# A change to a kernel

A Trainium2 kernel in raw Bass. Each change is traced through the code before it is run; then its result is given, and at the end why.

## The inputs

From the reference program:

~~~python
kernel_name = 'mk_dlrm_tower_d1_rec_r8_8ad175'
~~~

The reference program's inputs, by name, type and shape:

~~~text
dense_ctx: float32 [1024, 16]
ids: int32 [1024, 39]
tbl_0: float32 [12500, 16]
tbl_1: float32 [125000, 16]
tbl_2: float32 [125000, 16]
tbl_3: float32 [1250, 16]
tbl_4: float32 [1250, 16]
tbl_5: float32 [1250, 16]
tbl_6: float32 [1250, 16]
tbl_7: float32 [1250, 16]
tbl_8: float32 [12500, 16]
tbl_9: float32 [125000, 16]
tbl_10: float32 [12500, 16]
tbl_11: float32 [12500, 16]
tbl_12: float32 [1250, 16]
tbl_13: float32 [1000, 16]
tbl_14: float32 [1250, 16]
tbl_15: float32 [12500, 16]
tbl_16: float32 [12500, 16]
tbl_17: float32 [125000, 16]
tbl_18: float32 [125000, 16]
tbl_19: float32 [125000, 16]
tbl_20: float32 [1000, 16]
tbl_21: float32 [1000, 16]
tbl_22: float32 [125000, 16]
tbl_23: float32 [1250, 16]
tbl_24: float32 [125000, 16]
tbl_25: float32 [1000, 16]
tbl_26: float32 [12500, 16]
tbl_27: float32 [125000, 16]
tbl_28: float32 [125000, 16]
tbl_29: float32 [125000, 16]
tbl_30: float32 [125000, 16]
tbl_31: float32 [1250, 16]
tbl_32: float32 [1250, 16]
tbl_33: float32 [1250, 16]
tbl_34: float32 [1000, 16]
tbl_35: float32 [1250, 16]
tbl_36: float32 [1250, 16]
tbl_37: float32 [125000, 16]
tbl_38: float32 [125000, 16]
W_top1: float32 [400, 512]
b_top1: float32 [512]
W_top2: float32 [512, 256]
b_top2: float32 [256]
W_top3: float32 [256, 1]
L0_rec_f0: float32 [1521, 128]
L0_rec_f1: float32 [4992, 128]
L0_rec_f2: float32 [4992, 128]
~~~

## The kernel

This version passes the check below. Parts that the changes do not touch are left out, as marked.

~~~python
from contextlib import ExitStack
import concourse.bass as bass
from concourse import mybir
F32 = mybir.dt.float32
F32R = mybir.dt.float32r
I32 = mybir.dt.int32
ALU = mybir.AluOpType
ACT = mybir.ActivationFunctionType
AX = mybir.AxisListType
P = 128
B, NF, D = 1024, 39, 16
M = 128
BT = B // P
QG = 4
GB = P // QG
GN = GB * D
JT = GN // P
TB = P // D
TPB = QG * JT
NG = QG * BT
NT = TPB * BT
FC = NF + 1
SHIFTS = NF // 2 + 1
BLK = P // NF
K0 = -(-SHIFTS // BLK)
K0_ROWS = [NF * sum(k + K0 * j < SHIFTS for j in range(BLK)) for k in range(K0)]
SEL = BLK * NF
SEQ = SEL + K0 - 1
ROW_PARTS = [(0, NF), (NF, NF), (2 * NF, NF), (SEL, SEQ - SEL)]
RING = 3
CH = 10
CH_F = [range(4 * c, min(4 * c + 4, NF)) for c in range(CH)]
UNITS = CH // 2
UB = 3
SCALED_UNITS = (0, 2, 4)
SCALED = tuple(c for c in range(CH) if c // 2 in SCALED_UNITS)
NSC = len(SCALED)
SUM_SLOT = 3
R0, FUSE2, FUSE3, R1, JOIN, FUSE6, FUSE7, MERGE, R2 = 1, 2, 6, 10, 11, 12, 16, 20, 21
NST = 21
FREED = {0: R0, 1: R0, 2: FUSE2 + 3, 3: FUSE3 + 3, 4: R1, 5: R1, 6: FUSE6 + 3, 7: FUSE7 + 3, 8: R2, 9: R2}
SLOTS = JT * CH
AT_SUM = [12 + 3 * k for k in range(K0)]
AT_G = 5
AT_X = 2
AT_SCALARS = SLOTS - 1
L2_PARTS = 3
L2_F = NF // L2_PARTS
L2_SLICES = [range(0, 4), range(4, 7), range(7, 10), range(10, 13)]
EARLY = 16
FIRST_EARLY = 4
AHEAD = 10
# ... lines 53 to 55 left out
        bt, q = divmod(g, QG)
# ... lines 57 to 68 left out
        bt, q = divmod(g, QG)
# ... lines 70 to 78 left out
def mlp_in_group(g):
    bt, q = divmod(g, QG)
    if q == 0 and bt >= 2:
        return bt - 2
    return BT - 2 if g == NG - 1 else None
def mlp_tile(g):
    return 0 if g % QG == 0 else 1
S_USE = small_bank_uses()
C_USE = sum_bank_uses()
X_BEFORE = {u: sum(v[0] == "x" and S_USE[v] < n for v in S_USE) for u, n in S_USE.items()}
S_BEFORE = {u: n - X_BEFORE[u] for u, n in S_USE.items()}
def gathers_in_tile(t):
    if t < TPB - AHEAD:
        n, tiles = NF - EARLY, TPB - AHEAD
        return 1, range(EARLY + n * t // tiles, EARLY + n * (t + 1) // tiles)
    step, u = divmod(t + AHEAD, TPB)
    u, tiles = u - 2, TPB - 2
    if step + 1 >= BT or u < 0:
        return None
    return step + 1, range(NF * u // tiles, NF * (u + 1) // tiles)
def build(nc, dense, ids, tables, w1, b1, w2, b2, w3, f0, f1, f2, out):
    ctx = ExitStack()
    with ctx:
        def sb(name, shape, dt=F32):
            return ctx.enter_context(nc.sbuf_tensor(name, shape, dt))
        def ps(name, cols=512):
            return ctx.enter_context(nc.psum_tensor(name, [P, cols], F32))
        def sem(name):
            return ctx.enter_context(nc.semaphore(name))
        f1_high = sb("f1_high", [P, NF, M], F32R)
        f1_low = sb("f1_low", [P, NF, M], F32R)
        f2_sb = sb("f2_sb", [P, NF, M])
        f0_sum = sb("f0_sum", [SEL, K0, M])
        w1_sb = sb("w1_sb", [P, 3, 512])
        w1_dense = sb("w1_dense", [D, 512])
        w2_sb = sb("w2_sb", [P, 4, 256])
        w3_sb = sb("w3_sb", [P, 2])
        b1_sb = sb("b1_sb", [P, 4])
        b2_sb = sb("b2_sb", [P, 2])
# ... lines 118 to 120 left out
        rows = sb("rows", [P, NF * D])
        rows_seq = sb("rows_seq", [P, D, SEQ])
        x_seq = sb("x_seq", [SEQ, 2, P, D])
        base = sb("base", [SEL, 2, GN])
        shifted = sb("shifted", [SEL, K0 - 1, GN])
        pairs = sb("pairs", [SEL, RING, GN])
        cur0_high = sb("cur0_high", [P, 2, GN], F32R)
        cur0_low = sb("cur0_low", [P, 2, GN], F32R)
        x_col = sb("x_col", [P, QG, JT, FC])
        sum_a = sb("sum_a", [P, 2, M])
        sum_b = sb("sum_b", [P, 2, M])
        part = sb("part", [P, 2, M])
        cur1 = sb("cur1", [P, 2, M])
        x_block = sb("x_block", [P, 2, JT, TB * FC])
        G = sb("G", [P, 2 * FC * P])
        f1_raw = G[:, 0:NF * M]
        f0_mirror = G[0:SEL, FC * P:FC * P + K0 * M].rearrange("p (k m) -> p k m", m=M)
        dense_sb = G[:, FC * P + K0 * M:FC * P + K0 * M + BT * D].rearrange("p (t c) -> p t c", t=BT)
        z0, z2 = sb("z0", [P, 3 * P]), sb("z2", [P, P])
        z_dense = sb("z_dense", [D, B])
        h1 = sb("h1", [P, 4, P])
        h2 = sb("h2", [P, 2, P])
        y = sb("y", [1, B])
        Y = ps("Y", 2 * UB * 512)
        S = ps("S")
        C = ps("C")
        ids_in = sem("ids_in")
        gathered = sem("gathered")
        consts_made, block_ready, ones_set = sem("consts_made"), sem("block_ready"), sem("ones_set")
        mirror_zero, f0_in, f0_ready = sem("mirror_zero"), sem("f0_in"), sem("f0_ready")
        f1_in, f1_high_ready, f1_ready = [sem(f"f1_in{i}") for i in range(3)], sem("f1_high_ready"), sem("f1_ready")
        f2_in, dense_in, mlp_in = sem("f2_in"), sem("dense_in"), sem("mlp_in")
        dense_filled, dense_read = sem("dense_filled"), sem("dense_read")
        first_filled, first_read, rest_read = sem("first_filled"), sem("first_read"), sem("rest_read")
        first_rows, rows_taken, x_read = sem("first_rows"), sem("rows_taken"), sem("x_read")
        based = [sem("based_even"), sem("based_odd")]
        copied = [sem(f"copied{k}") for k in range(1, K0)]
        pool_copied = sem("pool_copied")
        first_pairs, pairs_ready = sem("first_pairs"), sem("pairs_ready")
        cur0_summed, cur0_high_ready, cur0_ready = sem("cur0_summed"), sem("cur0_high_ready"), sem("cur0_ready")
        c_read = sem("c_read")
        y_filled, scaled, acc_steps = sem("y_filled"), sem("scaled"), sem("acc_steps")
        s_filled, s_read, block_made = sem("s_filled"), sem("s_read"), sem("block_made")
        l2_filled = sem("l2_filled")
        m1_filled, m2_filled, m3_filled, y_ready = sem("m1_filled"), sem("m2_filled"), sem("m3_filled"), sem("y_ready")
        t1_filled, t1_read, t2_filled, t2_read, t3_filled = (
            sem("t1_filled"), sem("t1_read"), sem("t2_filled"), sem("t2_read"), sem("t3_filled"))
        y_out = sem("y_out")
        f1_cuts = [13, 26, 39]
        def f0_pieces():
            for k in range(K0):
                for p0 in range(0, K0_ROWS[k], NF):
                    a = [(f - K0 * (p0 // NF)) % NF for f in range(NF)]
                    b = [(f + k) % NF for f in range(NF)]
                    for mirror in (False, True)[:1 + (b != a)]:
                        src = [NF * v + u if mirror else NF * u + v for u, v in zip(a, b)]
                        cuts = [0] + [f for f in range(1, NF) if src[f] - src[f - 1] != NF + 1] + [NF]
                        for lo, hi in zip(cuts, cuts[1:]):
                            yield mirror, k, p0 + lo, hi - lo, src[lo], NF + 1
        pieces = list(f0_pieces())
        def load_f0(eng, mirrored):
            for mirror, k, p0, n, first, step in pieces:
                if mirror == mirrored:
                    dst = (f0_mirror if mirror else f0_sum)[p0:p0 + n, k, :]
                    eng.dma_start(dst, f0[first:first + step * (n - 1) + 1:step, :]).then_inc(f0_in, 16)
        def bank(t, c):
            b = 2 * ((UNITS * t + c // 2) % UB) + c % 2
            return Y[:, 512 * b:512 * (b + 1)]
        def unit(t, u):
            b = 2 * ((UNITS * t + u) % UB)
            return Y[:, 512 * b:512 * (b + 2)].rearrange("p (s m) -> p m s", m=M)
        def x_cols(bt, q):
            return x_seq[:, bt % 2, :, :].rearrange("p b d -> p (b d)")[:, GN * q:GN * (q + 1)]
        def g_half(bt):
            return G[:, (bt % 2) * (FC * P):(bt % 2 + 1) * (FC * P)].rearrange("p (f b) -> p f b", b=P)
        by_dim = rows[:].rearrange("p (f d) -> p d f", d=D)
        def row_part(lo, n):
            return rows_seq[:, :, lo:lo + n], by_dim[:, :, 0:n]
        def base_copy(eng, g, j):
            off = -K0 * j % NF
            eng.dma_start(base[j * NF:(j + 1) * NF, g % 2, :], x_cols(*divmod(g, QG))[off:off + NF, :])\
               .then_inc(based[g % 2], 16)
        POOL_COPIES = (5, 6)
        def shift_copy(eng, g, k):
            done = pool_copied if g == 0 and k in POOL_COPIES else copied[k - 1]
            cols = x_cols(*divmod(g, QG))
            r = K0_ROWS[k]
            eng.dma_start(shifted[0:r, k - 1, :], cols[k:k + r, :]).then_inc(done, 16)
        blk = ctx.enter_context(nc.Block())
        @blk.sync
        def _(sp):
            sp.dma_start(ids_sb[:], ids.rearrange("(t p) f -> p t f", p=P)).then_inc(ids_in, 16)
            load_f0(sp, False)
            sp.wait_ge(first_read, 4)
            for j in (0, 1):
                base_copy(sp, 0, j)
            for k in (2, 4):
                shift_copy(sp, 0, k)
            for g in range(1, NG):
                bt, q = divmod(g, QG)
                if bt == 0:
                    sp.wait_ge(rest_read, 4)
                elif q == 0:
                    sp.wait_ge(x_read, JT * bt)
                if g >= 3:
                    sp.wait_ge(pairs_ready, K0 * (g - 2))
                elif g == 2:
                    sp.wait_ge(first_pairs, K0)
                for j in range(BLK):
                    base_copy(sp, g, j)
                for k in range(1, K0):
                    if g >= 2:
                        sp.wait_ge(pairs_ready, K0 * (g - 2) + k + 1)
                    else:
                        sp.wait_ge(first_pairs, k + 1)
                    shift_copy(sp, g, k)
                if g == 1:
                    sp.dma_start(f2_sb[:], f2.rearrange("(f g) m -> g f m", g=M)).then_inc(f2_in, 16)
                    sp.dma_start(w1_sb[:], w1[0:3 * P, :].rearrange("(k p) n -> p k n", p=P)).then_inc(mlp_in, 16)
                    sp.dma_start(w1_dense[:], w1[3 * P:3 * P + D, :]).then_inc(mlp_in, 16)
                    sp.dma_start(w2_sb[:], w2.rearrange("(k p) n -> p k n", p=P)).then_inc(mlp_in, 16)
                    sp.dma_start(b1_sb[:], b1.rearrange("(m p) -> p m", p=P),
                                 allow_slow_non_contiguous=True).then_inc(mlp_in, 16)
                    sp.dma_start(b2_sb[:], b2.rearrange("(m p) -> p m", p=P),
                                 allow_slow_non_contiguous=True).then_inc(mlp_in, 16)
                    sp.dma_start(w3_sb[:], w3.rearrange("(k p) o -> p (k o)", p=P),
                                 allow_slow_non_contiguous=True).then_inc(mlp_in, 16)
            sp.wait_ge(c_read, C_USE["mlp", BT - 2, 2] + 1)
            sp.dma_start(out[0:B - P, :].rearrange("b o -> o b"), y[:, 0:B - P]).then_inc(y_out, 16)
            sp.wait_ge(y_ready, 1)
            sp.dma_start(out[B - P:B, :].rearrange("b o -> o b"), y[:, B - P:B]).then_inc(y_out, 16)
            sp.wait_ge(y_out, 32)
        @blk.gpsimd
        def _(pool):
            pool.memset(ident[:], 0.0).then_inc(consts_made, 1)
            pool.memset(block[:], 1.0).then_inc(consts_made, 1)
            pool.wait_ge(consts_made, 2)
            pool.affine_select(out=ident[:], in_=ident[:], compare_op=ALU.not_equal, fill=1.0, base=0,
                               pattern=[[-1, P]], channel_multiplier=1).then_inc(consts_made, 1)
            pool.affine_select(out=block[:], in_=block[:], compare_op=ALU.is_ge, fill=0.0, base=0,
                               pattern=[[-D, TB]], channel_multiplier=1).then_inc(block_ready, 1)
            pool.wait_ge(block_ready, 1)
            pool.affine_select(out=block[:], in_=block[:], compare_op=ALU.is_ge, fill=0.0, base=D - 1,
                               pattern=[[D, TB]], channel_multiplier=-1).then_inc(block_ready, 1)
            def gather(bt, fs):
                for f in fs:
                    pool.indirect_dma_start(
                        out=rows[:, f * D:(f + 1) * D], out_offset=None, in_=tables[f],
                        in_offset=bass.IndirectOffsetOnAxis(ap=ids_sb[:, bt, f:f + 1], axis=0),
                    ).then_inc(gathered, 16)
            def take_rows(bt, j):
                if j == 0:
                    pool.wait_ge(gathered, 16 * NF * (bt + 1))
                    if bt > 1:
                        pool.wait_ge(s_filled, S_USE["x", bt - 1, JT - 1] + 1)
                    else:
                        pool.wait_ge(first_filled, 4)
                lo, n = ROW_PARTS[j]
                pool.tensor_copy(*row_part(lo, n)).then_inc(rows_taken, 1)
            def spread(g):
                bt, q = divmod(g, QG)
                pool.wait_ge(s_read, S_BEFORE["scalars", g] + 1)
                if g >= 2:
                    pool.wait_ge(s_filled, S_USE["G", JT * (g - 1) - 1] + 1)
                for j in range(JT):
                    ins = pool.tensor_tensor(
                        x_block[:, q % 2, j, :].rearrange("p (b f) -> p b f", b=TB),
                        x_col[:, q, j, :].unsqueeze(1).broadcast_to([P, TB, FC]),
                        block[:].unsqueeze(2).broadcast_to([P, TB, FC]), ALU.mult)
                ins.then_inc(block_made, 1)
            def pair(g, k):
                z = K0 * g + k
                r = K0_ROWS[k]
                pool.wait_ge(cur0_summed, z - RING + 1)
                if k == 0:
                    pool.wait_ge(based[g % 2], 16 * BLK * (g // 2 + 1))
                    shift = x_cols(*divmod(g, QG))[0:r, :]
                else:
                    pool.wait_ge(copied[k - 1], 16 * (g if k in POOL_COPIES else g + 1))
                    shift = shifted[0:r, k - 1, :]
                pool.tensor_tensor(pairs[0:r, z % RING, :], shift, base[0:r, g % 2, :], ALU.mult)\
                    .then_inc(pairs_ready, 1)
            pool.wait_ge(ids_in, 16)
            gather(0, range(NF))
            pool.wait_ge(gathered, 16 * NF)
            pool.tensor_copy(*row_part(2 * NF, NF)).then_inc(first_rows, 1)
            pool.wait_ge(first_rows, 4)
            gather(1, range(FIRST_EARLY))
            pool.wait_ge(first_read, 4)
            for k in POOL_COPIES:
                shift_copy(pool, 0, k)
            gather(1, range(FIRST_EARLY, EARLY))
            pool.wait_ge(ones_set, 1)
            pool.wait_ge(block_ready, 2)
            spread(0)
            for g in range(NG):
                bt, q = divmod(g, QG)
                for j in range(JT):
                    t = JT * g + j
                    now = gathers_in_tile(t)
                    fs = list(now[1]) if now else []
                    if now and now[0] > 1 and now[1][0] == 0:
                        pool.wait_ge(rows_taken, len(ROW_PARTS) * (now[0] - 1))
                    if q == 1 and j >= 2 and bt + 1 < BT:
                        for part in ((0, 1), (2, 3))[j - 2]:
                            take_rows(bt + 1, part)
                    ks = ((0, 1, 2), (3, 4), (5, 6), ())[j] if g + 1 < NG else ()
                    for i in range(max(len(ks), len(fs))):
                        if i < len(ks):
                            pair(g + 1, ks[i])
                        if i < len(fs):
                            gather(now[0], fs[i:i + 1])
                    if j == JT - 1 and g + 1 < NG:
                        spread(g + 1)
        @blk.scalar
        def _(act):
            lo = 0
            for i, hi in enumerate(f1_cuts):
                act.dma_start(f1_raw[:, lo * M:hi * M].rearrange("p (f m) -> p f m", m=M),
                              f1.rearrange("(f g) m -> g f m", g=M)[:, lo:hi, :]).then_inc(f1_in[i], 16)
                lo = hi
            act.dma_start(dense_sb, dense.rearrange("(t p) c -> p t c", p=P)).then_inc(dense_in, 16)
            lo = 0
            for i, hi in enumerate(f1_cuts):
                act.wait_ge(f1_in[i], 16)
                act.activation(f1_high[:, lo:hi, :].rearrange("p f m -> p (f m)"), f1_raw[:, lo * M:hi * M],
                               ACT.Copy).then_inc(f1_high_ready, 1)
                lo = hi
            load_f0(act, True)
            for h in range(2):
                act.wait_ge(dense_filled, h + 1)
                act.activation(z_dense[:, h * 512:(h + 1) * 512], Y[0:D, (4 + h) * 512:(5 + h) * 512],
                               ACT.Copy).then_inc(dense_read, 1)
            act.wait_ge(gathered, 16 * NF)
            act.activation(*row_part(0, NF), ACT.Copy).then_inc(first_rows, 1)
            for i in (0, 2):
                act.wait_ge(first_filled, i + 1)
                act.activation(x_seq[:, 0, 0:GB, 4 * i:4 * i + 4],
                               Y[0:SEQ, 512 * i:512 * (i + 1)].rearrange("p (d b) -> p b d", d=4)[:, 0:GB, :],
                               ACT.Copy).then_inc(first_read, 1)
            act.wait_ge(first_read, 4)
            base_copy(act, 0, 2)
            for k in (1, 3):
                shift_copy(act, 0, k)
            for i in range(4):
                act.activation(x_seq[:, 0, GB:P, 4 * i:4 * i + 4],
                               Y[0:SEQ, 512 * i:512 * (i + 1)].rearrange("p (d b) -> p b d", d=4)[:, GB:P, :],
                               ACT.Copy).then_inc(rest_read, 1)
            def read_transposes(bt, i):
                act.wait_ge(s_filled, S_USE["x", bt, i] + 1)
                act.activation(x_seq[:, bt % 2, :, 4 * i:4 * i + 4],
                               S[0:SEQ, :].rearrange("p (d b) -> p b d", d=4), ACT.Copy).then_inc(x_read, 1)
            def read_scalars(g):
                act.wait_ge(s_filled, S_USE["scalars", g] + 1)
                act.activation(x_col[:, g % QG, :, 0:NF],
                               S[:, 0:JT * 2 * NF].rearrange("p (j f) -> p j f", j=JT)[:, :, 0:NF],
                               ACT.Copy).then_inc(s_read, 1)
            def split_cur0(g):
                act.wait_ge(cur0_summed, K0 * (g + 1))
                act.activation(cur0_high[:, g % 2, :], C[:], ACT.Copy).then_inc(cur0_high_ready, 1)
            def read_g(t):
                act.wait_ge(s_filled, S_USE["G", t] + 1)
                b0 = TB * (t % TPB)
                act.activation(g_half(t // TPB)[:, :, b0:b0 + TB],
                               S[:, 0:TB * FC].rearrange("p (b f) -> p f b", b=TB),
                               ACT.Copy).then_inc(s_read, 1)
            def scale_chunk(t, c):
                act.wait_ge(y_filled, CH * t + c + 1)
                where = bank(t, c)
                for i, f in enumerate(CH_F[c]):
                    ins = act.activation(where[:, i * M:(i + 1) * M], where[:, i * M:(i + 1) * M], ACT.Copy,
                                         scale=x_col[:, t // JT % QG, t % JT, f:f + 1])
                ins.then_inc(scaled, 1)
            def relu1(bt, n):
                act.wait_ge(m1_filled, n)
                for m in range(4):
                    ins = act.activation(h1[:, m, :], C[:, m * P:(m + 1) * P], ACT.Relu, bias=b1_sb[:, m:m + 1])
                ins.then_inc(c_read, 1)
            def relu2(bt, n):
                act.wait_ge(m2_filled, n)
                for m in range(2):
                    ins = act.activation(h2[:, m, :], C[:, m * P:(m + 1) * P], ACT.Relu, bias=b2_sb[:, m:m + 1])
                ins.then_inc(c_read, 1)
            def read_y(bt, n):
                act.wait_ge(m3_filled, n)
                act.activation(y[:, bt * P:(bt + 1) * P], C[0:1, 0:P], ACT.Copy).then_inc(c_read, 1)
            read_scalars(0)
            read_scalars(1)
            split_cur0(0)
            for g in range(NG):
                bt, q = divmod(g, QG)
                mlp = mlp_in_group(g)
                if mlp == 0:
                    act.wait_ge(mlp_in, 96)
                for j in range(JT):
                    t = JT * g + j
                    with_mlp = mlp is not None and j == mlp_tile(g)
                    for c in range(CH):
                        if c in SCALED:
                            scale_chunk(t, c)
                        if c == 1:
                            if q == 2 and bt + 1 < BT:
                                read_transposes(bt + 1, j)
                            if j == JT - 1 and g + 1 < NG:
                                split_cur0(g + 1)
                            if with_mlp:
                                relu1(mlp, mlp + 1)
                        if c == AT_G:
                            if t:
                                read_g(t - 1)
                            if with_mlp:
                                relu2(mlp, mlp + 1)
                    if with_mlp:
                        read_y(mlp, mlp + 1)
                    if j == JT - 1 and g + 2 < NG:
                        read_scalars(g + 2)
            read_g(NT - 1)
            for m in range(4):
                act.wait_ge(t1_filled, m + 1)
                act.activation(h1[:, m, :], Y[:, (2 + m) * 512:(2 + m) * 512 + P], ACT.Relu,
                               bias=b1_sb[:, m:m + 1]).then_inc(t1_read, 1)
            for m in range(2):
                act.wait_ge(t2_filled, m + 1)
                act.activation(h2[:, m, :], Y[:, m * 512:m * 512 + P], ACT.Relu,
                               bias=b2_sb[:, m:m + 1]).then_inc(t2_read, 1)
            act.wait_ge(t3_filled, 1)
            act.activation(y[:, B - P:B], S[0:1, 0:P], ACT.Copy).then_inc(y_ready, 1)
        @blk.vector
        def _(dve):
            dve.memset(f0_mirror[0:NF, 0, :], 0.0).then_inc(mirror_zero, 1)
            dve.memset(x_col[:, :, :, NF:FC], 1.0).then_inc(ones_set, 1)
            dve.wait_ge(f0_in, 16 * len(pieces))
            dve.wait_ge(mirror_zero, 1)
            n = K0 - 1
            dve.tensor_tensor(f0_sum[:, 0:n, :], f0_sum[:, 0:n, :], f0_mirror[:, 0:n, :], ALU.add).then_inc(f0_ready, 1)
            r = K0_ROWS[n]
            dve.tensor_tensor(f0_sum[0:r, n, :], f0_sum[0:r, n, :], f0_mirror[0:r, n, :], ALU.add).then_inc(f0_ready, 1)
            dve.wait_ge(gathered, 16 * NF)
            dve.tensor_copy(*row_part(NF, NF)).then_inc(first_rows, 1)
            dve.tensor_copy(*row_part(SEL, SEQ - SEL)).then_inc(first_rows, 1)
            for i in (1, 3):
                dve.wait_ge(first_filled, i + 1)
                dve.tensor_copy(x_seq[:, 0, 0:GB, 4 * i:4 * i + 4],
# ... lines 464 to 466 left out
            for i, hi in enumerate(f1_cuts):
                dve.wait_ge(f1_high_ready, i + 1)
                dve.tensor_tensor(f1_low[:, lo:hi, :].rearrange("p f m -> p (f m)"), f1_raw[:, lo * M:hi * M],
                                  f1_high[:, lo:hi, :].rearrange("p f m -> p (f m)").bitcast(F32),
                                  ALU.subtract).then_inc(f1_ready, 1)
                lo = hi
            for k in range(K0):
                r = K0_ROWS[k]
                if k >= RING:
                    dve.wait_ge(cur0_summed, k - RING + 1)
                if k == 0:
                    dve.wait_ge(first_read, 4)
                    dve.wait_ge(based[0], 16 * BLK)
                    shift = x_cols(0, 0)[0:r, :]
                else:
                    if k in POOL_COPIES:
                        dve.wait_ge(pool_copied, 16 * len(POOL_COPIES))
                    else:
                        dve.wait_ge(copied[k - 1], 16)
                    shift = shifted[0:r, k - 1, :]
                dve.tensor_tensor(pairs[0:r, k % RING, :], shift, base[0:r, 0, :], ALU.mult).then_inc(first_pairs, 1)
            def split_cur0(g):
                dve.wait_ge(cur0_high_ready, g + 1)
                dve.tensor_tensor(cur0_low[:, g % 2, :], C[:], cur0_high[:, g % 2, :].bitcast(F32),
                                  ALU.subtract).then_inc(cur0_ready, 1)
                dve.tensor_reduce(z0[:, GB * g % (3 * P):GB * g % (3 * P) + GB],
                                  C[:].rearrange("p (b d) -> p b d", d=D), AX.X, ALU.add).then_inc(c_read, 1)
            def layer2_read(bt, part):
                z = z2[:]
                dve.wait_ge(l2_filled, L2_PARTS * bt + part + 1)
                if part == 0:
                    dve.tensor_copy(z, C[:, 0:P]).then_inc(c_read, 1)
                else:
                    dve.wait_ge(c_read, C_USE["l2", bt, part])
                    dve.tensor_tensor(z, C[:, 0:P], z, ALU.add).then_inc(c_read, 1)
            def fuse(t, c, first, starts):
                n0 = NST * t
                q, j = t // JT % QG, t % JT
                dve.wait_ge(y_filled, CH * t + c + 1)
                for i, f in enumerate(CH_F[c]):
                    acc = (sum_a, sum_b)[(i + starts) % 2][:, t % 2, :]
                    src = bank(t, c)[:, i * M:(i + 1) * M]
                    x = x_col[:, q, j, f:f + 1]
                    if c == 2 and i == 1:
                        dve.tensor_scalar(acc, src, x, None, ALU.mult).then_inc(acc_steps, 1)
                    else:
                        before = first + i - 2
                        if c == 2 and i == 0:
                            before = R0
                        if c == 6:
                            before = (FUSE3 + 3, JOIN)[i] if i < 2 else before
                        dve.wait_ge(acc_steps, n0 + before)
                        dve.scalar_tensor_tensor(acc, src, x, acc, ALU.mult, ALU.add).then_inc(acc_steps, 1)
            def tile(t, g, q, j):
                n0 = NST * t
                dve.wait_ge(scaled, NSC * t + 2)
                dve.tensor_reduce(sum_a[:, t % 2, :], unit(t, 0), AX.X, ALU.add).then_inc(acc_steps, 1)
                fuse(t, 2, FUSE2, 0)
                fuse(t, 3, FUSE3, 0)
                if j == 0 and q and g >= QG:
                    layer2_read(g // QG - 1, q - 1)
                if j == JT - 1 and g + 1 < NG:
                    split_cur0(g + 1)
                dve.wait_ge(scaled, NSC * t + 4)
                dve.tensor_reduce(part[:, t % 2, :], unit(t, 2), AX.X, ALU.add).then_inc(acc_steps, 1)
                dve.wait_ge(acc_steps, n0 + R1)
                dve.tensor_tensor(sum_a[:, t % 2, :], sum_a[:, t % 2, :], part[:, t % 2, :], ALU.add)\
                   .then_inc(acc_steps, 1)
                fuse(t, 6, FUSE6, 1)
                fuse(t, 7, FUSE7, 1)
                dve.wait_ge(scaled, NSC * t + 6)
                dve.wait_ge(acc_steps, n0 + FUSE7 + 3)
                dve.tensor_tensor(bank(t, 9)[:, SUM_SLOT * M:], sum_a[:, t % 2, :], sum_b[:, t % 2, :], ALU.add)\
                   .then_inc(acc_steps, 1)
                dve.wait_ge(acc_steps, n0 + MERGE)
                dve.tensor_reduce(cur1[:, t % 2, :], unit(t, 4), AX.X, ALU.add).then_inc(acc_steps, 1)
            split_cur0(0)
            for g in range(NG):
                for j in range(JT):
                    tile(JT * g + j, g, g % QG, j)
            dve.wait_ge(l2_filled, L2_PARTS * (BT - 1) + 1)
            dve.tensor_copy(z2[:], C[:, 0:P]).then_inc(c_read, 1)
        @blk.tensor
        def _(pe):
# ... lines 551 to 557 left out
            def s_free(use):
                if S_BEFORE[use]:
                    pe.wait_ge(s_read, S_BEFORE[use])
                if X_BEFORE[use]:
                    pe.wait_ge(x_read, X_BEFORE[use])
            def transposes(bt, i):
                s_free(("x", bt, i))
                pe.wait_ge(rows_taken, len(ROW_PARTS) * bt)
                for n in range(4):
                    ins = pe.transpose(S[0:SEQ, n * P:(n + 1) * P], rows_seq[:, 4 * i + n, :], ident[:])
                ins.then_inc(s_filled, 1)
            def scalars(g):
                bt, q = divmod(g, QG)
                s_free(("scalars", g))
                if g == 0:
                    pe.wait_ge(first_read, 4)
                elif g < QG:
                    pe.wait_ge(rest_read, 4)
                else:
                    pe.wait_ge(x_read, JT * bt)
                for j in range(JT):
                    ins = pe.transpose(S[:, j * 2 * NF:(j + 1) * 2 * NF],
                                       x_cols(bt, q)[0:2 * NF, j * P:(j + 1) * P], ident[0:2 * NF, 0:2 * NF])
                ins.then_inc(s_filled, 1)
            def cur0_sum(g, k):
                z = K0 * g + k
                if k == 0 and g:
                    pe.wait_ge(c_read, C_USE["sum", g])
                if g:
                    pe.wait_ge(pairs_ready, z - K0 + 1)
                else:
                    pe.wait_ge(first_pairs, k + 1)
                r = K0_ROWS[k]
                pe.matmul(C[:], f0_sum[0:r, k, :], pairs[0:r, z % RING, :],
                          start=k == 0, stop=k == K0 - 1).then_inc(cur0_summed, 1)
            def g_product(t):
                s_free(("G", t))
                pe.wait_ge(acc_steps, NST * (t + 1))
                if t % JT == 0:
                    pe.wait_ge(block_made, t // JT + 1)
                pe.matmul(S[:, 0:TB * FC], cur1[:, t % 2, :], x_block[:, t // JT % 2, t % JT, :],
                          start=True, stop=True).then_inc(s_filled, 1)
            def layer2(bt, fs, first, end):
                half = g_half(bt)
                for f in fs:
                    ins = pe.matmul(C[:, 0:P], f2_sb[:, f, :], half[:, f, :], start=f == first, stop=f == end - 1)
                if fs[-1] == end - 1:
                    ins.then_inc(l2_filled, 1)
            def mlp1(bt, ms):
                cols = slice(P * bt, P * (bt + 1))
                for m in ms:
                    w = slice(m * P, (m + 1) * P)
                    pe.matmul(C[:, w], w1_dense[:, w], z_dense[:, cols], start=True, stop=False)
                    pe.matmul(C[:, w], w1_sb[:, 0, w], z0[:, P * (bt % 3):P * (bt % 3 + 1)], start=False, stop=False)
                    pe.matmul(C[:, w], w1_sb[:, 1, w], g_half(bt)[:, NF, :], start=False, stop=False)
                    ins = pe.matmul(C[:, w], w1_sb[:, 2, w], z2[:], start=False, stop=True)
                if ms[-1] == 3:
                    ins.then_inc(m1_filled, 1)
            def mlp2(bt):
                for m in range(2):
                    for k in range(4):
                        ins = pe.matmul(C[:, m * P:(m + 1) * P], w2_sb[:, k, m * P:(m + 1) * P], h1[:, k, :],
                                        start=k == 0, stop=k == 3)
                ins.then_inc(m2_filled, 1)
            def mlp3(bt):
                for k in range(2):
                    ins = pe.matmul(C[0:1, 0:P], w3_sb[:, k:k + 1], h2[:, k, :], start=k == 0, stop=k == 1)
                ins.then_inc(m3_filled, 1)
            def chunk(t, c):
                v = UNITS * t + c // 2 - UB
                if v >= 0 and (c % 2 == 0 or v % UNITS not in SCALED_UNITS):
                    pe.wait_ge(acc_steps, NST * (v // UNITS) + FREED[2 * (v % UNITS) + c % 2])
                g, j = divmod(t, JT)
                lo, hi = CH_F[c][0], CH_F[c][-1] + 1
# ... lines 632 to 637 left out
                pe.matmul(where, ch, wl, start=False, stop=False)
                pe.matmul(where, cl, wh, start=False, stop=True).then_inc(y_filled, 1)
            pe.wait_ge(first_rows, 4)
            for i in range(4):
                for n in range(4):
                    ins = pe.transpose(Y[0:SEQ, 512 * i + n * P:512 * i + (n + 1) * P], rows_seq[:, 4 * i + n, :], ident[:])
                ins.then_inc(first_filled, 1)
            scalars(0)
            pe.wait_ge(f0_ready, 2)
            for k in range(K0):
                cur0_sum(0, k)
            scalars(1)
            pe.wait_ge(f1_ready, len(f1_cuts))
            pe.wait_ge(dense_read, 2)
            pe.wait_ge(rest_read, 4)
            for g in range(NG):
                bt, q = divmod(g, QG)
                mlp = mlp_in_group(g)
                for s in range(SLOTS):
# ... lines 657 to 664 left out
                    if q and bt and s < len(L2_SLICES):
                        if s == 0:
                            pe.wait_ge(s_read, S_BEFORE["G", TPB * bt - 1] + 1)
                            pe.wait_ge(c_read, C_USE["l2", bt - 1, q - 1])
                        layer2(bt - 1, [L2_F * (q - 1) + f for f in L2_SLICES[s]], L2_F * (q - 1), L2_F * q)
                    if mlp is not None and j == mlp_tile(g):
# ... lines 671 to 691 left out
            def tail1(m, w, z, start, stop):
                return pe.matmul(Y[:, (2 + m) * 512:(2 + m) * 512 + P], w[:, m * P:(m + 1) * P], z,
                                 start=start, stop=stop)
# ... lines 695 to 722 left out
_INS = (["dense_ctx", "ids"] + [f"tbl_{i}" for i in range(39)]
        + ["W_top1", "b_top1", "W_top2", "b_top2", "W_top3", "L0_rec_f0", "L0_rec_f1", "L0_rec_f2"])
def kernel(**inputs):
# ... lines 726 to 731 left out
    for name in _INS:
        a = _np.ascontiguousarray(inputs[name])
        arrays[f"in_{name}_dram"] = a
        args[name] = nc.dram_tensor(f"in_{name}_dram", a.shape, _mybir.dt.from_np(a.dtype), kind="ExternalInput").ap()
    out = nc.dram_tensor("out_0_dram", (B, 1), _mybir.dt.float32, kind="ExternalOutput").ap()
# ... lines 737 to 742 left out
~~~

## The check

Each version is built for the chip and then run in the instruction-level simulator with its race detector on. The run must end, and the outputs must be finite and agree with the reference within bounds. A version can fail by a data race, a semaphore race, a deadlock, NaN or inf, wrong values, a read of memory that it has not written, or a refusal by the build. The simulator fills memory that was never written with NaN and refuses most reads of bytes that still belong to an earlier tile.

## Change 1, to the kernel above

~~~diff
--- before.py
+++ after.py
@@ -27,7 +27,7 @@
 SEL = BLK * NF
 SEQ = SEL + K0 - 1
 ROW_PARTS = [(0, NF), (NF, NF), (2 * NF, NF), (SEL, SEQ - SEL)]
-RING = 3
+RING = 2
 CH = 10
 CH_F = [range(4 * c, min(4 * c + 4, NF)) for c in range(CH)]
 UNITS = CH // 2
@@ -40,7 +40,8 @@
 NST = 21
 FREED = {0: R0, 1: R0, 2: FUSE2 + 3, 3: FUSE3 + 3, 4: R1, 5: R1, 6: FUSE6 + 3, 7: FUSE7 + 3, 8: R2, 9: R2}
 SLOTS = JT * CH
-AT_SUM = [12 + 3 * k for k in range(K0)]
+AT_SUM = [12, 15, 19, 22, 26, 30, 34]
+AT_ROUND = {(0, 1): 0, (0, 5): 1, (0, 9): 2, (1, 5): 3, (1, 9): 4, (2, 5): 5, (2, 9): 6}
 AT_G = 5
 AT_X = 2
 AT_SCALARS = SLOTS - 1
@@ -108,7 +109,8 @@
         f1_high = sb("f1_high", [P, NF, M], F32R)
         f1_low = sb("f1_low", [P, NF, M], F32R)
         f2_sb = sb("f2_sb", [P, NF, M])
-        f0_sum = sb("f0_sum", [SEL, K0, M])
+        f0_sum = sb("f0_sum", [SEL, K0, M], F32R)
+        f0_low = sb("f0_low", [SEL, K0, M], F32R)
         w1_sb = sb("w1_sb", [P, 3, 512])
         w1_dense = sb("w1_dense", [D, 512])
         w2_sb = sb("w2_sb", [P, 4, 256])
@@ -124,23 +126,26 @@
         base = sb("base", [SEL, 2, GN])
         shifted = sb("shifted", [SEL, K0 - 1, GN])
         pairs = sb("pairs", [SEL, RING, GN])
+        pairs_high = sb("pairs_high", [SEL, RING, GN], F32R)
+        pairs_low = sb("pairs_low", [SEL, RING, GN], F32R)
         cur0_high = sb("cur0_high", [P, 2, GN], F32R)
         cur0_low = sb("cur0_low", [P, 2, GN], F32R)
         x_col = sb("x_col", [P, QG, JT, FC])
         sum_a = sb("sum_a", [P, 2, M])
         sum_b = sb("sum_b", [P, 2, M])
-        part = sb("part", [P, 2, M])
+        part = sb("part", [P, M])
         cur1 = sb("cur1", [P, 2, M])
         x_block = sb("x_block", [P, 2, JT, TB * FC])
         G = sb("G", [P, 2 * FC * P])
         f1_raw = G[:, 0:NF * M]
         f0_mirror = G[0:SEL, FC * P:FC * P + K0 * M].rearrange("p (k m) -> p k m", m=M)
-        dense_sb = G[:, FC * P + K0 * M:FC * P + K0 * M + BT * D].rearrange("p (t c) -> p t c", t=BT)
+        f0_direct = G[0:SEL, FC * P + K0 * M:FC * P + 2 * K0 * M].rearrange("p (k m) -> p k m", m=M)
+        dense_sb = G[:, FC * P + 2 * K0 * M:FC * P + 2 * K0 * M + BT * D].rearrange("p (t c) -> p t c", t=BT)
         z0, z2 = sb("z0", [P, 3 * P]), sb("z2", [P, P])
         z_dense = sb("z_dense", [D, B])
         h1 = sb("h1", [P, 4, P])
         h2 = sb("h2", [P, 2, P])
-        y = sb("y", [1, B])
+        y = sb("y", [1, 2, P])
         Y = ps("Y", 2 * UB * 512)
         S = ps("S")
         C = ps("C")
@@ -148,6 +153,7 @@
         gathered = sem("gathered")
         consts_made, block_ready, ones_set = sem("consts_made"), sem("block_ready"), sem("ones_set")
         mirror_zero, f0_in, f0_ready = sem("mirror_zero"), sem("f0_in"), sem("f0_ready")
+        f0_high_ready, f0_low_ready = sem("f0_high_ready"), sem("f0_low_ready")
         f1_in, f1_high_ready, f1_ready = [sem(f"f1_in{i}") for i in range(3)], sem("f1_high_ready"), sem("f1_ready")
         f2_in, dense_in, mlp_in = sem("f2_in"), sem("dense_in"), sem("mlp_in")
         dense_filled, dense_read = sem("dense_filled"), sem("dense_read")
@@ -157,6 +163,7 @@
         copied = [sem(f"copied{k}") for k in range(1, K0)]
         pool_copied = sem("pool_copied")
         first_pairs, pairs_ready = sem("first_pairs"), sem("pairs_ready")
+        pairs_rounded, first_low, low_ready = sem("pairs_rounded"), sem("first_low"), sem("low_ready")
         cur0_summed, cur0_high_ready, cur0_ready = sem("cur0_summed"), sem("cur0_high_ready"), sem("cur0_ready")
         c_read = sem("c_read")
         y_filled, scaled, acc_steps = sem("y_filled"), sem("scaled"), sem("acc_steps")
@@ -181,7 +188,7 @@
         def load_f0(eng, mirrored):
             for mirror, k, p0, n, first, step in pieces:
                 if mirror == mirrored:
-                    dst = (f0_mirror if mirror else f0_sum)[p0:p0 + n, k, :]
+                    dst = (f0_mirror if mirror else f0_direct)[p0:p0 + n, k, :]
                     eng.dma_start(dst, f0[first:first + step * (n - 1) + 1:step, :]).then_inc(f0_in, 16)
         def bank(t, c):
             b = 2 * ((UNITS * t + c // 2) % UB) + c % 2
@@ -245,11 +252,7 @@
                                  allow_slow_non_contiguous=True).then_inc(mlp_in, 16)
                     sp.dma_start(w3_sb[:], w3.rearrange("(k p) o -> p (k o)", p=P),
                                  allow_slow_non_contiguous=True).then_inc(mlp_in, 16)
-            sp.wait_ge(c_read, C_USE["mlp", BT - 2, 2] + 1)
-            sp.dma_start(out[0:B - P, :].rearrange("b o -> o b"), y[:, 0:B - P]).then_inc(y_out, 16)
-            sp.wait_ge(y_ready, 1)
-            sp.dma_start(out[B - P:B, :].rearrange("b o -> o b"), y[:, B - P:B]).then_inc(y_out, 16)
-            sp.wait_ge(y_out, 32)
+            sp.wait_ge(y_out, 16 * BT)
         @blk.gpsimd
         def _(pool):
             pool.memset(ident[:], 0.0).then_inc(consts_made, 1)
@@ -291,15 +294,26 @@
             def pair(g, k):
                 z = K0 * g + k
                 r = K0_ROWS[k]
-                pool.wait_ge(cur0_summed, z - RING + 1)
                 if k == 0:
                     pool.wait_ge(based[g % 2], 16 * BLK * (g // 2 + 1))
                     shift = x_cols(*divmod(g, QG))[0:r, :]
                 else:
                     pool.wait_ge(copied[k - 1], 16 * (g if k in POOL_COPIES else g + 1))
                     shift = shifted[0:r, k - 1, :]
+                if g == 1 and k < RING:
+                    pool.wait_ge(first_low, K0)
                 pool.tensor_tensor(pairs[0:r, z % RING, :], shift, base[0:r, g % 2, :], ALU.mult)\
                     .then_inc(pairs_ready, 1)
+            def pair_low(g, k):
+                z = K0 * g + k
+                r = K0_ROWS[k]
+                pool.wait_ge(pairs_rounded, z + 1)
+                pool.tensor_tensor(pairs_low[0:r, z % RING, :], pairs[0:r, z % RING, :],
+                                   pairs_high[0:r, z % RING, :].bitcast(F32), ALU.subtract).then_inc(low_ready, 1)
+            LOW_STEPS = ((("pair", 0), ("pair", 1), ("low", 0), ("pair", 2), ("low", 1)),
+                         (("pair", 3), ("low", 2), ("pair", 4), ("low", 3)),
+                         (("pair", 5), ("low", 4), ("pair", 6), ("low", 5)),
+                         (("low", 6),))
             pool.wait_ge(ids_in, 16)
             gather(0, range(NF))
             pool.wait_ge(gathered, 16 * NF)
@@ -324,10 +338,11 @@
                     if q == 1 and j >= 2 and bt + 1 < BT:
                         for part in ((0, 1), (2, 3))[j - 2]:
                             take_rows(bt + 1, part)
-                    ks = ((0, 1, 2), (3, 4), (5, 6), ())[j] if g + 1 < NG else ()
-                    for i in range(max(len(ks), len(fs))):
-                        if i < len(ks):
-                            pair(g + 1, ks[i])
+                    steps = LOW_STEPS[j] if g + 1 < NG else ()
+                    for i in range(max(len(steps), len(fs))):
+                        if i < len(steps):
+                            kind, k = steps[i]
+                            (pair if kind == "pair" else pair_low)(g + 1, k)
                         if i < len(fs):
                             gather(now[0], fs[i:i + 1])
                     if j == JT - 1 and g + 1 < NG:
@@ -375,6 +390,17 @@
                 act.activation(x_col[:, g % QG, :, 0:NF],
                                S[:, 0:JT * 2 * NF].rearrange("p (j f) -> p j f", j=JT)[:, :, 0:NF],
                                ACT.Copy).then_inc(s_read, 1)
+            def round_pair(g, k):
+                z = K0 * g + k
+                r = K0_ROWS[k]
+                if g:
+                    act.wait_ge(pairs_ready, z - K0 + 1)
+                else:
+                    act.wait_ge(first_pairs, k + 1)
+                if z >= RING:
+                    act.wait_ge(cur0_summed, z - RING + 1)
+                act.activation(pairs_high[0:r, z % RING, :], pairs[0:r, z % RING, :], ACT.Copy)\
+                   .then_inc(pairs_rounded, 1)
             def split_cur0(g):
                 act.wait_ge(cur0_summed, K0 * (g + 1))
                 act.activation(cur0_high[:, g % 2, :], C[:], ACT.Copy).then_inc(cur0_high_ready, 1)
@@ -403,8 +429,18 @@
                 ins.then_inc(c_read, 1)
             def read_y(bt, n):
                 act.wait_ge(m3_filled, n)
-                act.activation(y[:, bt * P:(bt + 1) * P], C[0:1, 0:P], ACT.Copy).then_inc(c_read, 1)
+                if bt >= 2:
+                    act.wait_ge(y_out, 16 * (bt - 1))
+                act.activation(y[:, bt % 2, :], C[0:1, 0:P], ACT.Copy).then_inc(c_read, 1)
+                act.wait_ge(c_read, C_USE["mlp", bt, 2] + 1)
+                act.dma_start(out[bt * P:(bt + 1) * P, :].rearrange("b o -> o b"), y[:, bt % 2, :]).then_inc(y_out, 16)
             read_scalars(0)
+            act.wait_ge(f0_ready, 2)
+            act.activation(f0_sum[:, 0:K0 - 1, :], f0_direct[:, 0:K0 - 1, :], ACT.Copy).then_inc(f0_high_ready, 1)
+            r = K0_ROWS[K0 - 1]
+            act.activation(f0_sum[0:r, K0 - 1, :], f0_direct[0:r, K0 - 1, :], ACT.Copy).then_inc(f0_high_ready, 1)
+            for k in range(K0):
+                round_pair(0, k)
             read_scalars(1)
             split_cur0(0)
             for g in range(NG):
@@ -421,15 +457,17 @@
                         if c == 1:
                             if q == 2 and bt + 1 < BT:
                                 read_transposes(bt + 1, j)
-                            if j == JT - 1 and g + 1 < NG:
-                                split_cur0(g + 1)
                             if with_mlp:
                                 relu1(mlp, mlp + 1)
                         if c == AT_G:
+                            if j == JT - 1 and g + 1 < NG:
+                                split_cur0(g + 1)
                             if t:
                                 read_g(t - 1)
                             if with_mlp:
                                 relu2(mlp, mlp + 1)
+                        if (j, c) in AT_ROUND and g + 1 < NG:
+                            round_pair(g + 1, AT_ROUND[j, c])
                     if with_mlp:
                         read_y(mlp, mlp + 1)
                     if j == JT - 1 and g + 2 < NG:
@@ -444,17 +482,21 @@
                 act.activation(h2[:, m, :], Y[:, m * 512:m * 512 + P], ACT.Relu,
                                bias=b2_sb[:, m:m + 1]).then_inc(t2_read, 1)
             act.wait_ge(t3_filled, 1)
-            act.activation(y[:, B - P:B], S[0:1, 0:P], ACT.Copy).then_inc(y_ready, 1)
+            act.wait_ge(y_out, 16 * (BT - 2))
+            act.activation(y[:, (BT - 1) % 2, :], S[0:1, 0:P], ACT.Copy).then_inc(y_ready, 1)
+            act.wait_ge(y_ready, 1)
+            act.dma_start(out[B - P:B, :].rearrange("b o -> o b"), y[:, (BT - 1) % 2, :]).then_inc(y_out, 16)
         @blk.vector
         def _(dve):
             dve.memset(f0_mirror[0:NF, 0, :], 0.0).then_inc(mirror_zero, 1)
             dve.memset(x_col[:, :, :, NF:FC], 1.0).then_inc(ones_set, 1)
             dve.wait_ge(f0_in, 16 * len(pieces))
             dve.wait_ge(mirror_zero, 1)
-            n = K0 - 1
-            dve.tensor_tensor(f0_sum[:, 0:n, :], f0_sum[:, 0:n, :], f0_mirror[:, 0:n, :], ALU.add).then_inc(f0_ready, 1)
-            r = K0_ROWS[n]
-            dve.tensor_tensor(f0_sum[0:r, n, :], f0_sum[0:r, n, :], f0_mirror[0:r, n, :], ALU.add).then_inc(f0_ready, 1)
+            dve.tensor_tensor(f0_direct[:, 0:K0 - 1, :], f0_direct[:, 0:K0 - 1, :], f0_mirror[:, 0:K0 - 1, :], ALU.add)\
+               .then_inc(f0_ready, 1)
+            r = K0_ROWS[K0 - 1]
+            dve.tensor_tensor(f0_direct[0:r, K0 - 1, :], f0_direct[0:r, K0 - 1, :], f0_mirror[0:r, K0 - 1, :], ALU.add)\
+               .then_inc(f0_ready, 1)
             dve.wait_ge(gathered, 16 * NF)
             dve.tensor_copy(*row_part(NF, NF)).then_inc(first_rows, 1)
             dve.tensor_copy(*row_part(SEL, SEQ - SEL)).then_inc(first_rows, 1)
@@ -470,10 +512,19 @@
                                   f1_high[:, lo:hi, :].rearrange("p f m -> p (f m)").bitcast(F32),
                                   ALU.subtract).then_inc(f1_ready, 1)
                 lo = hi
+            dve.wait_ge(f0_high_ready, 2)
+            dve.tensor_tensor(f0_low[:, 0:K0 - 1, :], f0_direct[:, 0:K0 - 1, :],
+                              f0_sum[:, 0:K0 - 1, :].bitcast(F32), ALU.subtract).then_inc(f0_low_ready, 1)
+            r = K0_ROWS[K0 - 1]
+            dve.tensor_tensor(f0_low[0:r, K0 - 1, :], f0_direct[0:r, K0 - 1, :],
+                              f0_sum[0:r, K0 - 1, :].bitcast(F32), ALU.subtract).then_inc(f0_low_ready, 1)
+            def first_pair_low(k):
+                r = K0_ROWS[k]
+                dve.wait_ge(pairs_rounded, k + 1)
+                dve.tensor_tensor(pairs_low[0:r, k % RING, :], pairs[0:r, k % RING, :],
+                                  pairs_high[0:r, k % RING, :].bitcast(F32), ALU.subtract).then_inc(first_low, 1)
             for k in range(K0):
                 r = K0_ROWS[k]
-                if k >= RING:
-                    dve.wait_ge(cur0_summed, k - RING + 1)
                 if k == 0:
                     dve.wait_ge(first_read, 4)
                     dve.wait_ge(based[0], 16 * BLK)
@@ -485,6 +536,9 @@
                         dve.wait_ge(copied[k - 1], 16)
                     shift = shifted[0:r, k - 1, :]
                 dve.tensor_tensor(pairs[0:r, k % RING, :], shift, base[0:r, 0, :], ALU.mult).then_inc(first_pairs, 1)
+                if k:
+                    first_pair_low(k - 1)
+            first_pair_low(K0 - 1)
             def split_cur0(g):
                 dve.wait_ge(cur0_high_ready, g + 1)
                 dve.tensor_tensor(cur0_low[:, g % 2, :], C[:], cur0_high[:, g % 2, :].bitcast(F32),
@@ -525,14 +579,14 @@
                 fuse(t, 3, FUSE3, 0)
                 if j == 0 and q and g >= QG:
                     layer2_read(g // QG - 1, q - 1)
+                dve.wait_ge(scaled, NSC * t + 4)
+                dve.tensor_reduce(part[:], unit(t, 2), AX.X, ALU.add).then_inc(acc_steps, 1)
+                dve.wait_ge(acc_steps, n0 + R1)
+                dve.tensor_tensor(sum_a[:, t % 2, :], sum_a[:, t % 2, :], part[:], ALU.add)\
+                   .then_inc(acc_steps, 1)
+                fuse(t, 6, FUSE6, 1)
                 if j == JT - 1 and g + 1 < NG:
                     split_cur0(g + 1)
-                dve.wait_ge(scaled, NSC * t + 4)
-                dve.tensor_reduce(part[:, t % 2, :], unit(t, 2), AX.X, ALU.add).then_inc(acc_steps, 1)
-                dve.wait_ge(acc_steps, n0 + R1)
-                dve.tensor_tensor(sum_a[:, t % 2, :], sum_a[:, t % 2, :], part[:, t % 2, :], ALU.add)\
-                   .then_inc(acc_steps, 1)
-                fuse(t, 6, FUSE6, 1)
                 fuse(t, 7, FUSE7, 1)
                 dve.wait_ge(scaled, NSC * t + 6)
                 dve.wait_ge(acc_steps, n0 + FUSE7 + 3)
@@ -584,12 +638,14 @@
                 if k == 0 and g:
                     pe.wait_ge(c_read, C_USE["sum", g])
                 if g:
-                    pe.wait_ge(pairs_ready, z - K0 + 1)
+                    pe.wait_ge(low_ready, z - K0 + 1)
                 else:
-                    pe.wait_ge(first_pairs, k + 1)
+                    pe.wait_ge(first_low, k + 1)
                 r = K0_ROWS[k]
-                pe.matmul(C[:], f0_sum[0:r, k, :], pairs[0:r, z % RING, :],
-                          start=k == 0, stop=k == K0 - 1).then_inc(cur0_summed, 1)
+                high, low = pairs_high[0:r, z % RING, :], pairs_low[0:r, z % RING, :]
+                pe.matmul(C[:], f0_sum[0:r, k, :], high, start=k == 0, stop=False)
+                pe.matmul(C[:], f0_low[0:r, k, :], high, start=False, stop=False)
+                pe.matmul(C[:], f0_sum[0:r, k, :], low, start=False, stop=k == K0 - 1).then_inc(cur0_summed, 1)
             def g_product(t):
                 s_free(("G", t))
                 pe.wait_ge(acc_steps, NST * (t + 1))
@@ -643,7 +699,7 @@
                     ins = pe.transpose(Y[0:SEQ, 512 * i + n * P:512 * i + (n + 1) * P], rows_seq[:, 4 * i + n, :], ident[:])
                 ins.then_inc(first_filled, 1)
             scalars(0)
-            pe.wait_ge(f0_ready, 2)
+            pe.wait_ge(f0_low_ready, 2)
             for k in range(K0):
                 cur0_sum(0, k)
             scalars(1)
~~~

### Trace

1. Hunks in order.
 - `RING` 3→2.
 - `AT_SUM` becomes seven fixed slots; new `AT_ROUND` maps (tile, chunk) to k.
 - `f0_sum` becomes F32R; new `f0_low`.
 - New `pairs_high`, `pairs_low`; `part` loses a buffer; `f0_direct` is placed in `G` and `dense_sb` moves; `y` becomes [1, 2, P].
 - New semaphores `f0_high_ready`, `f0_low_ready`, `pairs_rounded`, `first_low`, `low_ready`.
 - `load_f0` targets `f0_direct`; sync keeps only the final `y_out` wait.
 - Pool: `pair` loses its `cur0_summed` wait; `pair_low` and `LOW_STEPS` are added.
 - ACT: `round_pair`, output DMAs, the f0 rounding, rounds in the loop; `split_cur0` moves from c==1 to c==5.
 - DVE: f0 sum in `f0_direct`, `f0_low`, `first_pair_low`; `split_cur0` moves after `fuse(t, 6, ...)`.
 - PE: three matmuls per k; waits on `low_ready`, `first_low`, `f0_low_ready`.

2. Constants. NF=39, BLK=3, SHIFTS=20, K0=7, SEL=117, SEQ=123. `K0_ROWS` is 117 for k=0..5 and 78 for k=6 (6 and 13 are below 20; 20 is not). GN=512, JT=4, TPB=16, BT=8, NG=32, SLOTS=40.

3. Space, per partition in bytes.
 - Before the change: the three f tensors 59904, f0_sum 3584, w1 8192, w2 4096, small weights 32, ids/ident/block about 1792 (declarations left out), rows 2496, rows_seq 7872, x_seq 16384, base 4096, shifted 12288, pairs 6144, cur0 pair 8192, x_col 2560, sums/part/cur1 4096, x_block 10240, G 40960, z0/z2 2048, z_dense 4096, h1/h2 3072, y 4096: 206240.
 - The change adds 3584 + 8192 and removes 2048 + 512 + 3072, net +6144: 212384.
 - The Trainium skill's SBUF page gives about 208 KiB usable, 212992. A few hundred bytes remain, and rounding of the small weights costs tens. It fits on these numbers, though the ids line is unseen.

4. `G` overlay. Mirror occupies columns 5120..6015, direct 6016..6911, dense 6912..7039, all under 10240 and beyond `f1_raw` (0..4991). The first `read_g` into half 1 is at t=16, long after the `f0_low` subtraction that PE waits for through `f0_low_ready`. No overlap in time.

5. f0 chain. DVE adds into `f0_direct` (`f0_ready` 2), ACT rounds into `f0_sum` (`f0_high_ready` 2), DVE subtracts (`f0_low_ready` 2), PE waits for 2. For k=6 all three use 78 rows, and the matmul reads `f0_sum[0:r, k, :]` with r=78. Every byte read is written first.

6. Group 0 ring. Could DVE overwrite `pairs` slot 0 at k=2 while ACT still rounds k=0? `first_pair_low(0)` is queued before pair 2 and waits `pairs_rounded` ≥ 1, which closes the ACT read. `pairs_high` at z=2 waits `cur0_summed` ≥ 1, and `pairs_low` at z=2 follows that through `pairs_rounded` ≥ 3. PE sum 0 needs `first_low` ≥ 1, available before pair 2. This chain advances to k=6 without a cycle.

7. Group 1 handover. z=7 uses slot 1 and z=8 slot 0. `pool.wait_ge(first_low, K0)` covers DVE's last reads. The steps pair 0, pair 1, low 0, pair 2 keep at most two pairs open; pair 2 overwrites what low 0 just read, and low 0 had waited for the round of that slot.

8. Removed waits. `pair` no longer waits for PE, since PE no longer reads `pairs`. The reuse guard now sits on ACT in `round_pair`: `act.wait_ge(cur0_summed, z - RING + 1)`. So ACT, an in-order queue, now stops for PE. Where does each stop fall against `AT_SUM`?
 - k=0 at slot 1 and k=1 at slot 5 need the previous group's sums 5 and 6 (slots 30, 34).
 - k=2 at (0, 9), slot 9, needs this group's sum 0, at slot 12.
 - k=3 at slot 15 needs sum 1 (15). k=4 at 19 needs sum 2 (19). k=5 at 25 needs sum 3 (22). k=6 at 29 needs sum 4 (26).
 The k=2 stop lies three slots ahead of its sum.

9. Can PE get from slot 9 to slot 12 while ACT stands at (0, 9)? `chunk` is partly left out, but its printed wait gives: slot 10 needs unit 2 of tile t, `FREED[4]`=R1=10, for which DVE needs `scaled` NSC*t+4, and ACT has passed chunk 5. Slot 11 has no such wait. Slot 12 needs unit 3, `FREED[6]`=FUSE6+3, which needs chunk 6 and earlier steps. In an ordinary group the sum can therefore proceed; the suspicion does not hold on chunk waits alone.

10. What else does sum 0 wait for? `if k == 0 and g: pe.wait_ge(c_read, C_USE["sum", g])`: every earlier use of bank `C` must have been read. `C` also carries the MLP. `mlp_in_group(8)` has bt=2, q=0, so it returns 0, and `mlp_tile(8)`=0: the MLP of batch tile 0 runs in tile 0, slots 0..9, under `j == mlp_tile(g)` on PE. Its three results in `C` are read by `relu1` (c==1), `relu2` (c==5) and `read_y`.

11. Where is `read_y` on ACT? It stands after the `for c in range(CH)` loop: `if with_mlp: read_y(mlp, mlp + 1)`. The new `if (j, c) in AT_ROUND and g + 1 < NG: round_pair(...)` is inside that loop, so at j=0, c=9 the round comes first.

12. Numbers at g=8. ACT issues `round_pair(9, 2)`: z=7*9+2=65, waiting `cur0_summed` ≥ 65-2+1=64. Sums of groups 0..8 give 63 increments, so the 64th is `cur0_sum(9, 0)`. PE runs that at slot 12 of group 8 and first waits `c_read` ≥ `C_USE["sum", 9]`. The body of `sum_bank_uses` is left out, but the printed `act.wait_ge(c_read, C_USE["mlp", bt, 2] + 1)` right after `read_y` shows that the value is a use's position and that its read raises the count by one. Tile 0's `mlp3(0)` precedes slot 12, so the sum's threshold includes `read_y(0)`'s increment.

13. Could another increment of `c_read` fill the gap? Apart from DVE's copy into `z2` after the group loop, the other incrementers are `relu1`, `relu2`, `split_cur0` and `layer2_read`, each tied to its own `C` use. The next split needs all of group 9's sums, and the next `layer2_read` is in group 9. None is available. So ACT waits for PE's sum (9, 0), PE waits for `read_y(0)`, and `read_y(0)` is queued behind ACT's wait. DVE then stalls on `scaled` for tile 33, and Pool stalls in its low steps.

14. Remaining places. The later `split_cur0` at slot 35 follows sum 6 at slot 34, whose inputs come from the round at slot 29. The output DMA from ACT waits for its own `read_y` through `c_read`, and reuse of `y` waits `y_out` 16*(bt-1); the total 16*BT matches eight DMAs. The three matmuls keep one `start` and one `stop` in a single chain. Nothing printed here fails before group 8.

15. Forecast: groups 0..7 contain no MLP and can advance; group 8 closes the cycle round_pair(9, 2) → cur0_sum(9, 0) → read_y(0) → round_pair(9, 2) on every schedule. No race or bad value was found ahead of it, so the run is expected to stop in a deadlock.

Verdict before the run: it deadlocks (chance of passing: 4 in 100).

### Result

The version failed with a data race.

~~~text
RaceCondition: Single-core race (core 0)
WRITE(pairs) without proper synchronization with prior op READ(pairs) which is DVE instruction #16, but this WRITE is only synchronized with DVE instructions through #14.
Prior Instruction I-7726 : DVE TensorTensor wait:S[pairs_rounded]>=1 out=[dt.float32r@pairs_low_set:[[1024, 117], [1, 512]]] in=[dt.float32@pairs_set:[[1024, 117], [1, 512]], dt.float32@pairs_high_set:[[1024, 117], [1, 512]]] op=AluOpType.subtract  update:S[first_low]++1
Current Instruction I-7728 : DVE TensorTensor wait:S[copied2]>=16 out=[dt.float32@pairs_set:[[1024, 117], [1, 512]]] in=[dt.float32@shifted_set+512:[[3072, 117], [1, 512]], dt.float32@base_set:[[1024, 117], [1, 512]]] op=AluOpType.mult  update:S[first_pairs]++1
~~~

## Trying a fix

The current write is DVE's `pairs` product for k=2. It reuses slot 0, which `first_pair_low(0)`, DVE instruction #16, reads. The write waits for `copied2` and is ordered only through #14: queue order, on which step 6 relied, is no completion wait, and `RING = 2` made this reuse begin at k=2. A repair needs DVE to wait for `first_low` of k-2. Pool's `pair` has the same slip against `pair_low`, and needs `low_ready` of z-2; both waits also cover ACT's read. Two further faults need mending. `read_y` counts `y_out` to 16*(bt-1) while output DMA bt-1 is already in flight and uncounted, and so does the tail, so both should count every DMA issued. Steps 11 to 13 found the cycle at group 8: `read_y` must precede the round at (0, 9).

~~~diff
--- before.py
+++ after.py
@@ -303,4 +303,6 @@
                 if g == 1 and k < RING:
                     pool.wait_ge(first_low, K0)
+                else:
+                    pool.wait_ge(low_ready, z - K0 - RING + 1)
                 pool.tensor_tensor(pairs[0:r, z % RING, :], shift, base[0:r, g % 2, :], ALU.mult)\
                     .then_inc(pairs_ready, 1)
@@ -431,5 +433,5 @@
                 act.wait_ge(m3_filled, n)
                 if bt >= 2:
-                    act.wait_ge(y_out, 16 * (bt - 1))
+                    act.wait_ge(y_out, 16 * bt)
                 act.activation(y[:, bt % 2, :], C[0:1, 0:P], ACT.Copy).then_inc(c_read, 1)
                 act.wait_ge(c_read, C_USE["mlp", bt, 2] + 1)
@@ -467,8 +469,8 @@
                             if with_mlp:
                                 relu2(mlp, mlp + 1)
+                        if with_mlp and c == CH - 1:
+                            read_y(mlp, mlp + 1)
                         if (j, c) in AT_ROUND and g + 1 < NG:
                             round_pair(g + 1, AT_ROUND[j, c])
-                    if with_mlp:
-                        read_y(mlp, mlp + 1)
                     if j == JT - 1 and g + 2 < NG:
                         read_scalars(g + 2)
@@ -483,5 +485,5 @@
                                bias=b2_sb[:, m:m + 1]).then_inc(t2_read, 1)
             act.wait_ge(t3_filled, 1)
-            act.wait_ge(y_out, 16 * (BT - 2))
+            act.wait_ge(y_out, 16 * (BT - 1))
             act.activation(y[:, (BT - 1) % 2, :], S[0:1, 0:P], ACT.Copy).then_inc(y_ready, 1)
             act.wait_ge(y_ready, 1)
@@ -526,4 +528,6 @@
             for k in range(K0):
                 r = K0_ROWS[k]
+                if k >= RING:
+                    dve.wait_ge(first_low, k - RING + 1)
                 if k == 0:
                     dve.wait_ge(first_read, 4)
~~~

Each overwrite of `pairs` now waits for the subtraction two products earlier, already queued, so neither wait can stall its own engine. Moving `read_y` ahead of the round frees bank `C` before sum (9, 0), and the `y_out` waits leave no issued DMA uncounted. No buffer grows. The remaining risk is the left-out PE body: an MLP or sum slot placed otherwise than the trace assumes could still close a cycle. The printed order makes a pass likely. Chance of passing: 85 in 100.

The patched version passed the check.

The pass confirms the patched whole in simulation, not on a chip, and the reported race is gone; no run tested the `y_out` and `read_y` hunks alone. The waits before the overwrites of `pairs` can hold their engine until the subtraction completes; what they cannot do is lock it by standing ahead of the subtraction that they need. Moving `read_y` rests on where left-out PE lines place the MLP. The `y_out` waits also add an order that the two halves of `y` do not need: from batch tile 2 on, each read into `y` waits for the previous tile's output DMA, though that DMA reads the other half. A semaphore per half would avoid it.

## Why change 1 failed

The rule comes from the message: issue order on DVE does not order a write after a read. In the passing kernel PE was the reader of `pairs`, and `dve.wait_ge(cur0_summed, k - RING + 1)` covered it; the change deleted that wait and made DVE a reader.

Harm on a chip is not shown by this run: the fault here is a write after a read, and the stale same-engine reads that the Trainium skill's Vector page measures are reads after a write.

The trace in hindsight. Step 6 went wrong. It asked about slot 0 at k=2, but closed on "`first_pair_low(0)` is queued before pair 2 and waits `pairs_rounded` ≥ 1". That closes the ACT read only; DVE's own read was assumed finished because it was issued first. The line `dve.wait_ge(acc_steps, n0 + before)` shows the code waiting on its own engine elsewhere.

Step 7 repeats it on Pool: "pair 2 overwrites what low 0 just read", with no wait on `low_ready`. The DVE products at k=3 to 6 lack the same wait on `first_low`; had they been ordered, this Pool pair would likely have been reported (not run).

Step 14 accepted the reuse of `y` on the count 16*(bt-1). Output DMA bt-1 is already issued then, and its increments are ordered neither after the wait nor after those it counts, so by the rule for counted waits they race. No run reported this.

Step 14's "Nothing printed here fails before group 8" does not hold, and step 15's forecast of a deadlock fails with it, because the run already stops in group 0's products. The deadlock of steps 10 to 13 was not run, but is likely real: 63 sums against a wait for 64, with `read_y` queued behind. The patched version does not have it, since `read_y` now comes before the round at (0, 9).

To carry over. When one engine reads a buffer and later overwrites it, look for a semaphore wait or an explicit drain before the overwrite that proves the read complete, either directly or through another engine that itself waited for the read. Queue order did not satisfy this checker.
